# A change to a kernel

A Trainium2 kernel in raw Bass. Each change is traced through the code before it is run; then its result is given, and at the end why.

## The inputs

From the reference program:

~~~python
kernel_name = 'mk_gnn_preln_d1_gnn_r8_5211be'
_drawn_inputs = setup_inputs
def setup_inputs(seed: int=0):
    np.random.seed(seed)
    _w = jnp.asarray
    def _rec_inputs():
        import jax
        import jax.numpy as jnp
        _gk = jax.random.key(seed)
        x = -0.000202 + 1 * jax.random.normal(jax.random.fold_in(_gk, 1), (12500, 64), jnp.float32)
        src = jax.random.randint(jax.random.fold_in(_gk, 2), (400000,), 0, 12500, jnp.int32)
        dst = jax.random.randint(jax.random.fold_in(_gk, 3), (400000,), 0, 12500, jnp.int32)
        _o = jnp.argsort(dst, stable=True)
        src = src[_o]
        dst = dst[_o]
        edge_weight1 = 9.9816e-05 + 0.999782 * jax.random.normal(jax.random.fold_in(_gk, 12), (400000, 1), jnp.float32)
        return (x, src, dst, edge_weight1)
    x, src, dst, edge_weight1 = _rec_inputs()
    def _L0_gnn_setup():
        import jax, jax.numpy as jnp
        import numpy as np
        N = 12500
        E = 156250
        H = 64
        T = 2
        def _gru_cell(inp, h, Wih, bih, Whh, bhh):
            gi = inp @ Wih.T + bih
            gh = h @ Whh.T + bhh
            i_r, i_z, i_n = jnp.split(gi, 3, axis=1)
            h_r, h_z, h_n = jnp.split(gh, 3, axis=1)
            r = jax.nn.sigmoid(i_r + h_r)
            z = jax.nn.sigmoid(i_z + h_z)
            n = jnp.tanh(i_n + r * h_n)
            return (1.0 - z) * n + z * h
        key = jax.random.key(seed)
        ks = jax.random.split(key, 10)
        s = 0.1
        return {'x': jax.random.normal(ks[0], (N, H), dtype=jnp.float32), 'edge_index': jax.random.randint(ks[1], (2, E), 0, N, dtype=jnp.int64), 'edge_attr': jax.random.normal(ks[2], (E, 1), dtype=jnp.float32), 'msg_W': jax.random.normal(ks[3], (T, H, 2 * H + 1), dtype=jnp.float32) * s, 'msg_b': jax.random.normal(ks[4], (T, H), dtype=jnp.float32) * s, 'gru_Wih': jax.random.normal(ks[5], (T, 3 * H, H), dtype=jnp.float32) * s, 'gru_bih': jax.random.normal(ks[6], (T, 3 * H), dtype=jnp.float32) * s, 'gru_Whh': jax.random.normal(ks[7], (T, 3 * H, H), dtype=jnp.float32) * s, 'gru_bhh': jax.random.normal(ks[8], (T, 3 * H), dtype=jnp.float32) * s}
    _L0_gnn_all = _L0_gnn_setup()
    _L0_gnn_in = {k: v for k, v in _L0_gnn_all.items() if k in ('msg_W', 'msg_b', 'gru_Wih', 'gru_bih', 'gru_Whh', 'gru_bhh')}
    del _L0_gnn_all
    return {'x': x, 'src': src, 'dst': dst, 'edge_weight1': edge_weight1, 'L0_gnn_msg_W': _L0_gnn_in['msg_W'], 'L0_gnn_msg_b': _L0_gnn_in['msg_b'], 'L0_gnn_gru_Wih': _L0_gnn_in['gru_Wih'], 'L0_gnn_gru_bih': _L0_gnn_in['gru_bih'], 'L0_gnn_gru_Whh': _L0_gnn_in['gru_Whh'], 'L0_gnn_gru_bhh': _L0_gnn_in['gru_bhh']}
def setup_inputs(seed=0):
    import zlib
    import numpy as np
    out = dict(_drawn_inputs(seed))
    spreads = {}
    factors = {}
    for name, (base, spread) in spreads.items():
        noise = np.random.default_rng([zlib.crc32(name.encode()), seed]).standard_normal(out[name].shape)
        drawn = base * np.exp(spread * noise) if base else spread * noise
        out[name] = jnp.asarray(drawn.astype(out[name].dtype))
    for name, factor in factors.items():
        out[name] = (out[name] * factor).astype(out[name].dtype)
    return out
~~~

## The kernel

This version passes the check below. Parts that the changes do not touch are left out, as marked.

~~~python
from contextlib import ExitStack
import concourse.bass as bass
from concourse import mybir
P = 128
F32 = mybir.dt.float32
F16 = mybir.dt.float16
BF16 = mybir.dt.bfloat16
I32 = mybir.dt.int32
I16 = mybir.dt.int16
U8 = mybir.dt.uint8
ALU = mybir.AluOpType
ACT = mybir.ActivationFunctionType
AX = mybir.AxisListType
EPS = 1e-5
SLOTS = 64
F16_TOP = 60000.0
LO = 2048.0
UJ = 4
# ... lines 19 to 22 left out
HALVES = (slice(0, 64), slice(64, 128))
class Chain:
    def __init__(self, engine, sem):
        self.engine, self.sem, self.at = engine, sem, 0
# ... lines 27 to 30 left out
def wait(engine, sem, value):
    if not isinstance(value, int) or value > 0:
        engine.wait_ge(sem, value)
def past(i, n):
    return not isinstance(i, int) or i >= n
def in_pairs(engine, n, body):
    for i in range(min(PEELED, n)):
        body(i, i % 2, i // 2)
    if n // 2 > PEELED // 2:
        with engine.Fori(PEELED // 2, n // 2) as i:
            body(2 * i, 0, i)
            body(2 * i + 1, 1, i)
    if n % 2 and n > PEELED:
        body(n - 1, 0, n // 2)
# ... lines 45 to 47 left out
        q, at, reach = 1 << (n - 1).bit_length() - 1, 0, run
# ... lines 49 to 72 left out
def along(t, n):
    return t.rearrange("p (a o) -> p a o", o=1).broadcast_to([t.shape[0], t.shape[1], n])
def across(t, n):
    return t.rearrange("p (o b) -> p o b", o=1).broadcast_to([t.shape[0], n, t.shape[1]])
def build(nc, x, src, dst, attr, msg_W, msg_b, Wih, bih, Whh, bhh, out):
    N, H = x.shape
    E = src.shape[0]
    ROUNDS = msg_W.shape[0]
    NT = -(-N // P)
    NP = NT * P
    TAIL = N - (NT - 1) * P
    ET = E // P
    C = P
# ... lines 86 to 88 left out
    NU = -(-J // UJ)
# ... lines 90 to 93 left out
    HA = H + 2
    G = 3 * H
# ... lines 96 to 98 left out
    SUM_AT, TURN_AT, GATES_AT, SIGMOID_AT, TANH_AT = [min(k, NU - 2) for k in (3, 6, 9, 12, 1)]
    def units_of(q):
        return range(q * UQ, min(q * UQ + UQ, NU))
    with ExitStack() as ctx:
# ... lines 103 to 106 left out
        def sb(name, shape, dt=F32, scope=ctx):
            return scope.enter_context(nc.sbuf_tensor(fresh(name), shape, dt))
        def ps(name, shape, dt=F32, scope=ctx):
            return scope.enter_context(nc.psum_tensor(fresh(name), shape, dt))
        def sem(name):
            return ctx.enter_context(nc.semaphore(name))
        path_sems = {}
        def path_sem(name):
            if name not in path_sems:
                path_sems[name] = sem(name)
            return path_sems[name]
        def dram(name, shape, dt=F32):
            return nc.dram_tensor(name, shape, dt, kind="Internal").ap()
        def gru_buffers(scope):
# ... lines 121 to 126 stand in the diff
        lanes_dram = dram("lanes_dram", [NT, C * SLOTS], F16)
        sorted_dram = dram("sorted_dram", [C * SORTED + SLOTS, 2])
        h = sb("h", [P, NT, HA])
        ident = sb("ident", [P, P])
# ... lines 131 to 134 left out
        def plain(ins):
# ... lines 136 to 145 stand in the diff
        first = sb("first", [1, C], I32)
        spans = sb("spans", [1, C], I32)
# ... lines 148 to 156 left out
        turned = sem("turned")
# ... lines 158 to 164 left out
        rest_ready = sem("rest_ready")
# ... lines 166 to 171 left out
        tile_base = sb("tile_base", [P, NT], scope=pairs_scope)
# ... lines 173 to 178 stand in the diff
        src_in = sem("src_in")
        beyond = sb("beyond", [P, EW], BF16, scope=sort_scope)
        tile_step_i = sb("tile_step_i", [P, NT], I32, scope=sort_scope)
# ... lines 182 to 199 left out
        iota_i = sb("iota_i", [P, P], I32, scope=prep_scope)
# ... lines 201 to 204 left out
        with nc.Block() as block:
# ... lines 206 to 282 left out
            def _(dve):
                step = Chain(dve, dve_own)
                rows = h[:, :, 0:H]
# ... lines 286 to 292 left out
                nc.vector.tensor_scalar(below[:], tile_step_i[:], -1.0, 0.5, ALU.mult, ALU.add).then_inc(below_ready, 1)
                nc.vector.tensor_scalar(tile_base[:], tile_step_i[:], float(P), None, ALU.mult)
# ... lines 295 to 301 stand in the diff
                step(nc.vector.tensor_tensor(rows, rows, per_row(mean), ALU.subtract))
                step(nc.vector.tensor_tensor(wide, rows, rows, ALU.mult))
                step(nc.vector.tensor_reduce(total[:], wide, AX.X, ALU.add))
                nc.vector.tensor_scalar(var[:], total[:], 1.0 / H, EPS, ALU.mult, ALU.add).then_inc(var_ready, 1)
# ... lines 306 to 329 left out
        first_row = sb("first_row", [1, C], scope=sort_scope)
# ... lines 331 to 346 left out
        first_known = sem("first_known")
# ... lines 348 to 384 left out
        with nc.Block() as block:
            @block.gpsimd
# ... lines 387 to 392 stand in the diff
                sp.wait_ge(low_ready, 1)
# ... lines 394 to 399 stand in the diff
                    sp.dma_start(rows_now[:, bass.ds(c, 1), :].rearrange("p o f -> p (o f)"),
                                 parts_dram[0][bass.ds(at, P), :]).then_inc(windows_in, 16)
# ... lines 402 to 404 left out
            def _(te):
# ... lines 406 to 408 left out
            def _(act):
# ... lines 410 to 454 left out
            def _(dve):
                step = Chain(dve, dve_edges)
# ... lines 457 to 464 left out
                nc.vector.memset(planes[:, 0, EW:], float(1 << 22)).then_inc(keys_ready, 1)
                nc.vector.memset(planes[:, 1, EW:], 0.0).then_inc(vals_ready, 1)
                nc.vector.memset(limits[:, 0:1], -float(P - 1)).then_inc(limits_ready, 1)
                nc.vector.memset(limits[:, 1:2], -F16_TOP).then_inc(limits_ready, 1)
                dve.wait_ge(first_turned, 1)
                step(nc.vector.tensor_copy(first_row[:], ps_first[0:1, 0:C]))
                step(nc.vector.tensor_copy(first[:], first_row[:]))
                step(nc.vector.tensor_scalar(first_row[:], first_row[:], float(2 * P - 1), None, ALU.add))
                step(nc.vector.tensor_copy(spans[:], first_row[:]))
                nc.vector.tensor_scalar(spans[:], spans[:], 7, None, ALU.arith_shift_right).then_inc(first_known, 1)
                dve.wait_ge(keys_ready, 2)
                dve.wait_ge(vals_ready, 2)
                for n, before, blocks, run, (low, high, low_val, high_val) in steps():
                    swap = packed(wrong[n % 2], blocks, run)
                    wait(dve, lows_back, before)
                    wait(dve, swapped, before)
# ... lines 481 to 639 left out
        def only(bind, path):
            def bound(program):
                @bind
                def _(engine):
                    taken = engine.value_load(misfit[0:1, 0:1], min_val=0, max_val=1)
                    with engine.If(taken < 1 if path == TENSOR_PATH else taken > 0):
# ... lines 646 to 652 stand in the diff
            more = r + 1 < ROUNDS
            ring = NU if r == 0 else 4
# ... lines 655 to 682 stand in the diff
            def fetch_lanes(engine, s):
                for q in range(NQ):
                    wait(engine, dst1_ready, (s - 1) * NQ + q + 1)
# ... lines 686 to 691 left out
            with nc.Block() as block:
                @only(block.sync, TENSOR_PATH)
                def _(sp):
                    if not more:
                        def body(s, b, half):
                            fetch_lanes(sp, s)
                            if not past(s, 1):
                                with nc.allow_non_contiguous_dma(reason="rows of nodes"):
                                    sp.dma_start(x_rows[:, 0:NT - 1, :],
                                                 x[0:(NT - 1) * P, :].rearrange("(t p) f -> p t f", p=P)).then_inc(x_in, 16)
                                sp.dma_start(x_rows[0:TAIL, NT - 1, :], x[(NT - 1) * P:N, :]).then_inc(x_in, 16)
                        in_pairs(sp, NT, body)
                        return
                    with sp.Fori(0, C) as c:
                        at = sp.value_load(first[0:1, bass.ds(c, 1)], min_val=0, max_val=NP - P)
                        span = sp.value_load(spans[0:1, bass.ds(c, 1)], min_val=1, max_val=NT)
                        sp.wait_ge(new_stored, 16 * span)
                        sp.dma_start(rows_of[(r + 1) % 2][:, bass.ds(c, 1), :].rearrange("p o f -> p (o f)"),
                                     parts_dram[(r + 1) % 2][bass.ds(at, P), :]).then_inc(next_in, 16)
# ... lines 711 to 750 stand in the diff
                        q = u // UQ
                        if u % UQ == 0:
                            te.wait_ge(dst1_ready, s * NQ + q + 1)
                        wait(te, rows_ready, s * NU + u - 3)
                        for k, j in enumerate(pairs_of(u)):
                            for half in range(2):
                                c = 2 * j + half
                                if c < C:
                                    last = nc.tensor.matmul(
# ... lines 760 to 763 left out
                    def scatter(s, u, b):
# ... lines 765 to 770 left out
                        for k, j in enumerate(pairs_of(u)):
                            hot = src1[q][:, u - q * UQ, :, k]
                            row = rows[:, u % ring, k, :]
                            for at in HALVES:
                                last = nc.tensor.matmul(ps_sum[b][at, 0:width], hot[:, at], row,
# ... lines 776 to 794 stand in the diff
                        for u in range(NU):
                            gather(s, u)
                            if u >= LAG:
                                scatter(s, u - LAG, b)
                            elif later_tile:
                                scatter(s - 1, NU - LAG + u, 1 - b)
# ... lines 801 to 812 stand in the diff
                        act.wait_ge(gathered, s * NU + u + 1)
                        wait(act, scattered, s * NU + u - ring + 1)
# ... lines 815 to 818 left out
                    def take_sum(k, b):
                        act.wait_ge(scattered, (k + 1) * NU)
                        if r == 0:
# ... lines 822 to 838 stand in the diff
                        for u in range(NU):
                            take(s, u)
# ... lines 841 to 858 stand in the diff
                        n = min((q + 1) * QC, 2 * J) - q * QC
                        dve.wait_ge(lanes_in[q], 16 * s + 16)
                        wait(dve, gathered, done_with(s, q))
# ... lines 862 to 870 left out
                        nc.vector.tensor_tensor(src1[q][:, 0:len(units)],
                                                iota_units[:].rearrange("p (o l) k -> p o l k", o=1)
                                                .broadcast_to([P, len(units), P, UJ]),
                                                src_lane[:, bass.ds(s, 1), units[0] * UJ:(units[-1] + 1) * UJ]
# ... lines 875 to 914 stand in the diff
                        nc.vector.memset(rows[:, :, :, 2 * H + 2:2 * H + 3], 1.0).then_inc(ones_ready, 1)
# ... lines 916 to 941 stand in the diff
            attr_sb = sb("attr_sb", [P, ET], scope=scope)
# ... lines 943 to 947 left out
            before = sb("before", [P, HA], scope=scope)
            after = sb("after", [P, HA], scope=scope)
            same = sb("same", [P, P], scope=scope)
            dup = sb("dup", [P, P], scope=scope)
            ndup = sb("ndup", [P, 1], scope=scope)
# ... lines 953 to 958 stand in the diff
            ps_gates = [ps(f"ps_gates{b}", [P, 512], scope=scope) for b in range(2)]
            edges_in = path_sem(f"edges_in_{r}")
            stored = path_sem(f"stored_{r}")
# ... lines 962 to 971 left out
            with nc.Block() as block:
                @only(block.sync, GENERAL_PATH)
                def _(sp):
# ... lines 975 to 1006 left out
                    def body(i):
                        te.wait_ge(now_ready, 3 * i + 3)
                        nc.tensor.transpose(ps_a[:, 0:P], srcf[:].broadcast_to([P, P]), ident[:]).then_inc(srcT_ready, 1)
                        te.wait_ge(put_ready, i + 1)
                        te.wait_ge(h_got, 16 * i + 16)
                        nc.tensor.matmul(ps_b[:, 0:HA], same[:], payload[:], start=True, stop=True).then_inc(group_sum, 1)
# ... lines 1013 to 1016 left out
                def _(dve):
                    dve.wait_ge(edges_in, 48)
                    nc.vector.memset(payload[:, HA - 1:HA], 1.0)
                    def body(i):
# ... lines 1021 to 1040 left out
                        nc.vector.tensor_tensor(after[:], before[:], ps_b[:, 0:HA], ALU.add).then_inc(after_ready, 1)
                        nc.vector.tensor_copy(ndup[:], ndup[:]).then_inc(dve_edge, 1)
                    body(0)
# ... lines 1044 to 1052 stand in the diff
            tn_ready = path_sem(f"tn_ready_{r}")
            cand_ready = path_sem(f"cand_ready_{r}")
            h_new = path_sem(f"h_new_{r}")
            dve_gru = path_sem(f"dve_gru_{r}")
# ... lines 1057 to 1068 stand in the diff
                        nc.tensor.transpose(ps_T[0:HA, P:2 * P], hcur[b][:], ident[:])
# ... lines 1070 to 1077 stand in the diff
                def _(act):
                    def body(k, b, half):
                        act.wait_ge(T_turned, k + 1)
                        wait(act, gates_ready, 2 * half)
                        nc.scalar.activation(sumT[b][0:H, :], ps_T[0:H, 0:P], ACT.Copy).then_inc(T_ready, 1)
                        nc.scalar.activation(hT[b][:], ps_T[0:HA, P:2 * P], ACT.Copy).then_inc(T_ready, 1)
                        act.wait_ge(gi_ready, k + 1)
                        nc.scalar.activation(rz[b][:], gi[b][:, 0:2 * H], ACT.Sigmoid).then_inc(rz_ready, 1)
                        act.wait_ge(tn_ready, k + 1)
                        nc.scalar.activation(cand[b][:], tn[b][:], ACT.Tanh).then_inc(cand_ready, 1)
                    in_pairs(act, NT, body)
                @only(block.vector, GENERAL_PATH)
                def _(dve):
                    def body(k, b, half):
# ... lines 1092 to 1121 left out
        windows_scope.close()
# ... lines 1123 to 1131 stand in the diff
            def _(sp):
                with nc.allow_non_contiguous_dma(reason="rows of nodes"):
                    sp.dma_start(wide[:, 0:NT - 1, :], x[0:(NT - 1) * P, :].rearrange("(t p) f -> p t f", p=P)).then_inc(x_again, 16)
# ... lines 1135 to 1140 left out
            def _(dve):
# ... lines 1142 to 1162 left out
~~~

## The check

Each version is built for the chip and then run in the instruction-level simulator with its race detector on. The run must end, and the outputs must be finite and agree with the reference within bounds. A version can fail by a data race, a semaphore race, a deadlock, NaN or inf, wrong values, a read of memory that it has not written, or a refusal by the build. The simulator fills memory that was never written with NaN and refuses most reads of bytes that still belong to an earlier tile. The race detector takes semaphore waits and drains, with what follows from them, as order. Queue order serves between TensorE's matmuls and transposes, except in the row-tile case below; on another engine it does not order a compute instruction's write after an earlier compute instruction's read, whatever the distance. It also counts as data races, when nothing orders them, two engines on one PSUM bank and 32-partition quadrant, reads included; two matmuls from different row tiles of one tiling mode into one bank and quadrant; and two Pool instructions in which different Q7 cores both read or both write the same 16 partitions, the cores being counted from each operand's start partition. A wait on an engine's compute instruction covers its earlier compute instructions. Most reads of SBUF or PSUM bytes last written under another tensor's name are refused, padding included.

## Change 1, to the kernel above

~~~diff
--- before.py
+++ after.py
@@ -121,6 +121,8 @@
             return [[sb(f"{name}{b}", shape, scope=scope) for b in range(2)] for name, shape in
                     (("hcur", [P, HA]), ("sumT", [P, P]), ("hT", [HA, P]), ("gi", [P, G]), ("rz", [P, 2 * H]),
                      ("tn", [P, H]), ("cand", [P, H]))]
+        w_node_dram = dram("w_node_dram", [HA, ROUNDS, 4 * H + G])
+        w_sum_dram = dram("w_sum_dram", [H, ROUNDS, G])
         h_dram = dram("h_dram", [NP, H])
         sums_dram = dram("sums_dram", [NP, HA])
         parts_dram = [dram(f"parts_dram{b}", [NP, 2 * H], F16) for b in range(2)]
@@ -136,10 +138,13 @@
             return ins.wait_op(begun, 1, "sem-ge")
         zeros = sb("zeros", [P, HA])
         pick = sb("pick", [HA, 2])
-        w_sum = sb("w_sum", [P, ROUNDS, G])
-        w_node = sb("w_node", [HA, ROUNDS, 4 * H + G])
-        iota = sb("iota", [P, P], F16)
-        degree = sb("degree", [P, NT])
+        w_first = sb("w_first", [P, ROUNDS, 4 * H])
+        w_second = sb("w_second", [P, ROUNDS, 4 * H])
+        weights_zero = sem("weights_zero")
+        weights_in = sem("weights_in")
+        ident_low = sb("ident_low", [P, P])
+        iota_units = sb("iota_units", [P, P, UJ], F16)
+        edge_sums = sb("edge_sums", [P, NT, 2])
         src_lane = sb("src_lane", [P, NT, JP], F16)
         attr_slot = sb("attr_slot", [P, NT, JP])
         rows_now = sb("rows_now", [P, C, 2 * H], F16)
@@ -173,6 +178,8 @@
         planes = sb("planes", [P, 2, SORTED + 448], scope=pairs_scope)
         late = sb("late", [P, 2, SORTED], scope=pairs_scope)
         sort_scope = ctx.enter_context(ExitStack())
+        w_sum = sb("w_sum", [P, ROUNDS, G], scope=sort_scope)
+        w_node = sb("w_node", [HA, ROUNDS, 4 * H + G], scope=sort_scope)
         src_i = sb("src_i", [P, EW], I32, scope=sort_scope)
         dst_i = sb("dst_i", [P, SORTED], I32, scope=sort_scope)
         lane_f, attr_in = late[:, 0, 0:EW], late[:, 1, 0:EW]
@@ -295,7 +302,7 @@
                 nc.vector.memset(balance[:, 0:1], float(EW))
                 nc.vector.memset(balance[:, NT:NT + 1], -float(EW))
                 dve.wait_ge(rows_in, 32)
-                nc.vector.tensor_copy(iota[:], iota_i[:])
+                nc.vector.tensor_copy(iota_units[:], along(iota_i[:], UJ))
                 nc.vector.tensor_copy(lane_no[:], lane_no_i[:]).then_inc(begun, 1)
                 step(nc.vector.tensor_reduce(total[:], rows, AX.X, ALU.add))
                 step(nc.vector.tensor_scalar(mean[:], total[:], 1.0 / H, None, ALU.mult))
@@ -387,6 +394,12 @@
             def _(pool):
                 pool.wait_ge(high_ready, 1)
                 nc.gpsimd.tensor_tensor(rest, h[:, :, 0:H], parts[:, :, 0:H], ALU.subtract).then_inc(rest_ready, 1)
+                pool.wait_ge(rest_ready, 1)
+                nc.gpsimd.memset(w_first[:], 0.0).then_inc(weights_zero, 1)
+                pool.wait_ge(weights_zero, 1)
+                nc.gpsimd.memset(w_second[:], 0.0).then_inc(weights_zero, 1)
+                pool.wait_ge(weights_zero, 2)
+                nc.gpsimd.tensor_scalar(ident_low[:], ident[:], 1.0 / LO, None, ALU.mult)
             @block.sync
             def _(sp):
                 sp.dma_start(sorted_dram[C * SORTED:, :], zeros[0:SLOTS, 0:2]).then_inc(pads_out, 16)
@@ -394,6 +407,17 @@
                 with nc.allow_non_contiguous_dma(reason="rows of nodes"):
                     sp.dma_start(parts_dram[0].rearrange("(t p) f -> p t f", p=P), parts).then_inc(parts_out, 16)
                 sp.wait_ge(parts_out, 16)
+                sp.wait_ge(weights_zero, 2)
+                with nc.allow_non_contiguous_dma(reason="rows of weights"):
+                    for to, at in ((w_first[0:H, :, 0:G], w_sum[0:H, :, :]),
+                                   (w_first[H:2 * H, :, :], w_node[0:H, :, 0:4 * H]),
+                                   (w_second[0:H, :, 0:G], w_node[0:H, :, 4 * H:4 * H + G]),
+                                   (w_second[H:H + 1, :, :], w_node[H:H + 1, :, 0:4 * H]),
+                                   (w_second[H + 1:H + 2, :, 0:G], w_node[H + 1:HA, :, 4 * H:4 * H + G]),
+                                   (w_second[H + 2:H + 3, :, :], w_node[H + 1:HA, :, 0:4 * H]),
+                                   (w_node_dram, w_node[:]), (w_sum_dram, w_sum[0:H, :, :])):
+                        sp.dma_start(to, at).then_inc(weights_in, 16)
+                sp.wait_ge(weights_in, 16 * 8)
                 sp.wait_ge(first_known, 1)
                 with sp.Fori(0, C) as c:
                     at = sp.value_load(first[0:1, bass.ds(c, 1)], min_val=0, max_val=NP - P)
@@ -646,7 +670,9 @@
                         program(engine)
             return bound
         def sums_round(r, scope):
-            hcur, sumT, hT, gi, rz, tn, cand = gru_buffers(scope)
+            copied, extras, scaled, turned_now = [[sb(f"{name}{b}", [P, n], scope=scope) for b in range(2)] for name, n in
+                                          (("copied", H), ("extras", H), ("scaled", H), ("turned_now", 2 * P))]
+            rz, tn, cand = [sb(name, [P, 2, n], scope=scope) for name, n in (("rz", 2 * H), ("tn", H), ("cand", H))]
             lanes = [sb(f"lanes{q}", [P, QC * SLOTS], F16, scope=scope) for q in range(NQ)]
             dst1 = [sb(f"dst1{q}", [P, QC * SLOTS], F16, scope=scope) for q in range(NQ)]
             src1 = [sb(f"src1{q}", [P, UQ, P, UJ], F16, scope=scope) for q in range(NQ)]
@@ -655,28 +681,27 @@
             width = 2 * H + 4 if r == 0 else 2 * H
             rows = sb("rows", [P, ring, UJ, width], F16, scope=scope)
             x_rows = attr_slot[:].rearrange("p s j -> p (s j)")[:, 0:NT * H].rearrange("p (t f) -> p t f", t=NT)
-            out_rows = [sb(f"out_rows{b}", [P, H], scope=scope) for b in range(0 if more else 2)]
-            new_parts = [sb(f"new_parts{b}", [P, 2 * H], F16, scope=scope) for b in range(2 if more else 0)]
             if more:
-                new_rest = sb("new_rest", [P, H], scope=scope)
+                new_parts = sb("new_parts", [P, 2, 2 * H], F16, scope=scope)
+                new_rest = sb("new_rest", [P, 2, H], scope=scope)
+            else:
+                out_rows = sb("out_rows", [P, 2, H], scope=scope)
             ps_rows = [ps(f"ps_rows{b}", [P, 512], scope=scope) for b in range(4)]
-            iota_units = sb("iota_units", [P, P, UJ], F16, scope=scope)
             sums = [sb(f"sums{b}", [P, width], scope=scope) for b in range(2)]
             ps_sum = [ps(f"ps_sum{b}", [P, 512], scope=scope) for b in range(2)]
             ps_T = ps("ps_T2", [P, 512], scope=scope)
             ps_gates = ps("ps_gates", [P, 512], scope=scope)
-            names = ("rows_zero", "dst1_ready", "src1_ready", "gathered", "rows_ready", "scattered",
-                     "sum_ready", "sumT_ready", "attr_sum", "cur_ready", "turned", "hT_ready", "gates_ready", "gi_half", "gi_ready",
+            names = ("rows_zero", "dst1_ready", "src1_ready", "gathered", "rows_ready", "scattered", "sum_ready", "attr_sum",
+                     "extras_zero", "extras_ready", "scaled_ready", "copied_ready", "turned", "T_ready", "gates_ready",
                      "rz_ready", "tn_half", "tn_ready", "cand_ready", "mixed", "h_new", "ones_ready")
-            (rows_zero, dst1_ready, src1_ready, gathered, rows_ready, scattered,
-             sum_ready, sumT_ready, attr_sum, cur_ready, turned, hT_ready, gates_ready, gi_half, gi_ready,
-             rz_ready, tn_half, tn_ready, cand_ready, mixed, h_new, ones_ready) = [path_sem(f"{n}_{r}") for n in names]
+            (rows_zero, dst1_ready, src1_ready, gathered, rows_ready, scattered, sum_ready, attr_sum,
+             extras_zero, extras_ready, scaled_ready, copied_ready, turned, T_ready, gates_ready,
+             rz_ready, tn_half, tn_ready, cand_ready, mixed, h_new, ones_ready) = [path_sem(f"{n}_{r}") if more or n not in ("attr_sum", "ones_ready") else None for n in names]
             lanes_in = [path_sem(f"lanes_in{r}_{q}") for q in range(NQ)]
             new_own = path_sem(f"new_own{r}") if more else None
             new_low = path_sem(f"new_low{r}") if more else None
             new_stored = path_sem(f"new_stored{r}") if more else None
             next_in = path_sem(f"next_in{r}") if more else None
-            iota_ready = path_sem(f"iota_ready{r}")
             x_in = None if more else path_sem(f"x_in{r}")
             out_ready = None if more else path_sem(f"out_ready{r}")
             out_stored = None if more else path_sem(f"out_stored{r}")
@@ -711,40 +736,53 @@
                     sp.wait_ge(next_in, 16 * C)
                 @only(block.gpsimd, TENSOR_PATH)
                 def _(pool):
-                    def put_out(k, b, half, n=P):
-                        pool.wait_ge(h_new, k + 1)
-                        wait(pool, out_stored, 16 * k)
-                        plain(nc.gpsimd.tensor_tensor(out_rows[b][0:n, :], x_rows[0:n, bass.ds(k, 1), :].rearrange("p o f -> p (o f)"),
-                                                      h[0:n, bass.ds(k, 1), 0:H].rearrange("p o f -> p (o f)"),
-                                                      ALU.add)).then_inc(out_ready, 1)
-                        pool.wait_ge(out_ready, k + 1)
-                        plain(pool.dma_start(out[bass.ds(k * P, n), :], out_rows[b][0:n, :])).then_inc(out_stored, 16)
+                    def two(t, p):
+                        return t[:, bass.ds(2 * p, 2), 0:H]
+                    def copy_now(k, b):
+                        wait(pool, turned, k - 1)
+                        plain(nc.gpsimd.tensor_copy(copied[b][:], h[:, bass.ds(k, 1), 0:H].rearrange("p o f -> p (o f)"))).then_inc(copied_ready, 1)
+                    def put_out(p):
+                        pool.wait_ge(h_new, p + 1)
+                        wait(pool, out_stored, 32 * p)
+                        plain(nc.gpsimd.tensor_tensor(out_rows[:], two(x_rows, p), two(h, p), ALU.add)).then_inc(out_ready, 1)
+                        pool.wait_ge(out_ready, p + 1)
+                        for i in range(2):
+                            n = TAIL if isinstance(p, int) and 2 * p + i == NT - 1 else P
+                            plain(pool.dma_start(out[bass.ds((2 * p + i) * P, n), :], out_rows[0:n, i, :])).then_inc(out_stored, 16)
                     if not more:
-                        pool.wait_ge(x_in, 32)
-                        in_pairs(pool, NT - 1, put_out)
-                        put_out(NT - 1, (NT - 1) % 2, 0, TAIL)
+                        def body(s, b, half):
+                            copy_now(s, b)
+                            if b == 0 and past(s, 4):
+                                if not past(s, 5):
+                                    pool.wait_ge(x_in, 32)
+                                put_out(half - 2)
+                        in_pairs(pool, NT, body)
+                        for p in range(NT // 2 - 2, NT // 2):
+                            put_out(p)
                         pool.wait_ge(out_stored, 16 * NT)
                         return
-                    def store_rows(k, b):
-                        pool.wait_ge(h_new, k + 1)
-                        wait(pool, new_stored, 16 * k)
-                        now = h[:, bass.ds(k, 1), 0:H].rearrange("p o f -> p (o f)")
-                        plain(nc.gpsimd.tensor_copy(new_parts[b][:, 0:H], now)).then_inc(new_own, 1)
-                        pool.wait_ge(new_own, 2 * k + 1)
-                        wait(pool, new_low, k)
-                        plain(nc.gpsimd.tensor_tensor(new_rest[:], now, new_parts[b][:, 0:H], ALU.subtract)).then_inc(new_own, 1)
-                        pool.wait_ge(new_own, 2 * k + 2)
-                        plain(nc.gpsimd.tensor_scalar(new_parts[b][:, H:2 * H], new_rest[:], LO, None, ALU.mult)).then_inc(new_low, 1)
-                        pool.wait_ge(new_low, k + 1)
-                        plain(pool.dma_start(parts_dram[(r + 1) % 2][bass.ds(k * P, P), :], new_parts[b][:])).then_inc(new_stored, 16)
+                    def store_rows(p):
+                        pool.wait_ge(h_new, p + 1)
+                        wait(pool, new_stored, 32 * p)
+                        plain(nc.gpsimd.tensor_copy(new_parts[:, :, 0:H], two(h, p))).then_inc(new_own, 1)
+                        pool.wait_ge(new_own, 2 * p + 1)
+                        plain(nc.gpsimd.tensor_tensor(new_rest[:], two(h, p), new_parts[:, :, 0:H], ALU.subtract)).then_inc(new_own, 1)
+                        pool.wait_ge(new_own, 2 * p + 2)
+                        plain(nc.gpsimd.tensor_scalar(new_parts[:, :, H:2 * H], new_rest[:], LO, None, ALU.mult)).then_inc(new_low, 1)
+                        pool.wait_ge(new_low, p + 1)
+                        for i in range(2):
+                            plain(pool.dma_start(parts_dram[(r + 1) % 2][bass.ds((2 * p + i) * P, P), :],
+                                                 new_parts[:, i, :])).then_inc(new_stored, 16)
                     def body(s, b, half):
                         fetch_lanes(pool, s)
-                        if past(s, 3):
-                            store_rows(s - 3, 1 - b)
-                    in_pairs(pool, NT - 1, body)
-                    body(NT - 1, (NT - 1) % 2, (NT - 1) // 2)
-                    for k in range(NT - 3, NT):
-                        store_rows(k, k % 2)
+                        if past(s, 1):
+                            copy_now(s - 1, 1 - b)
+                        if b == 0 and past(s, 4):
+                            store_rows(half - 2)
+                    in_pairs(pool, NT, body)
+                    copy_now(NT - 1, (NT - 1) % 2)
+                    for p in range(NT // 2 - 2, NT // 2):
+                        store_rows(p)
                 @only(block.tensor, TENSOR_PATH)
                 def _(te):
                     def gather(s, u):
@@ -776,19 +814,29 @@
                                                         start=(j == 0), stop=(j == J - 1))
                         last.then_inc(scattered, 1)
                     def turn(k, b):
-                        te.wait_ge(cur_ready, k + 1)
-                        wait(te, hT_ready, k)
+                        te.wait_ge(copied_ready, k + 1)
+                        te.wait_ge(extras_ready, k + 1)
+                        te.wait_ge(scaled_ready, k + 1)
                         te.wait_ge(sum_ready, k + 1)
-                        wait(te, sumT_ready, k)
-                        nc.tensor.transpose(ps_T[:, P:2 * P], sums[b][:, 0:P], ident[:])
-                        nc.tensor.transpose(ps_T[0:HA, 0:P], hcur[b][:], ident[:]).then_inc(turned, 1)
-                    def gates(k, b):
-                        te.wait_ge(hT_ready, k + 1)
-                        te.wait_ge(sumT_ready, k + 1)
-                        wait(te, tn_ready, k)
-                        nc.tensor.matmul(ps_gates[:, 0:4 * H + G], hT[b][:], w_node[:, r, :], start=True, stop=False)
-                        nc.tensor.matmul(ps_gates[:, 0:G], sumT[b][:], w_sum[:, r, :], start=False,
-                                         stop=True).then_inc(gates_ready, 1)
+                        wait(te, T_ready, k)
+                        low, high = HALVES
+                        nc.tensor.matmul(ps_T[low, 0:P], sums[b][:, 0:H], ident[:], start=True, stop=False)
+                        nc.tensor.matmul(ps_T[high, 0:P], copied[b][:], ident[:], start=True, stop=True)
+                        nc.tensor.matmul(ps_T[low, 0:P], sums[b][:, H:2 * H], ident_low[:], start=False, stop=True)
+                        nc.tensor.matmul(ps_T[high, P:2 * P], extras[b][:], ident[:], start=True, stop=True)
+                        nc.tensor.matmul(ps_T[low, P:2 * P], scaled[b][:], ident[:], start=True, stop=True).then_inc(turned, 1)
+                    def gates(k, b, half):
+                        te.wait_ge(T_ready, k + 1)
+                        if b == 0:
+                            wait(te, tn_ready, half)
+                            wait(te, rz_ready, half)
+                        to = slice(4 * H * b, 4 * H * b + 4 * H)
+                        for at in HALVES:
+                            nc.tensor.matmul(ps_gates[at, to], turned_now[b][:, at], w_first[:, r, :], start=True, stop=False)
+                        for at in HALVES:
+                            last = nc.tensor.matmul(ps_gates[at, to], turned_now[b][:, P + at.start:P + at.stop], w_second[:, r, :],
+                                                    start=False, stop=True)
+                        last.then_inc(gates_ready, 1)
                     te.wait_ge(rows_zero, 1)
                     def body(s, b, half):
                         later_tile = past(s, 1)
@@ -801,12 +849,12 @@
                             if later_tile and u == TURN_AT:
                                 turn(s - 1, 1 - b)
                             if later_tile and u == GATES_AT:
-                                gates(s - 1, 1 - b)
+                                gates(s - 1, 1 - b, half - 1 if b == 0 else half)
                     in_pairs(te, NT, body)
                     for u in range(NU - LAG, NU):
                         scatter(NT - 1, u, (NT - 1) % 2)
                     turn(NT - 1, (NT - 1) % 2)
-                    gates(NT - 1, (NT - 1) % 2)
+                    gates(NT - 1, (NT - 1) % 2, (NT - 1) // 2)
                 @only(block.scalar, TENSOR_PATH)
                 def _(act):
                     def take(s, u):
@@ -822,17 +870,19 @@
                             wait(act, attr_sum, 2 * (k - 1))
                         wait(act, turned, k - 1)
                         nc.scalar.activation(sums[b][:], ps_sum[b][:, 0:width], ACT.Copy).then_inc(sum_ready, 1)
-                    def take_hT(k, b):
+                    def take_turned(k, b):
                         act.wait_ge(turned, k + 1)
-                        nc.scalar.activation(hT[b][:], ps_T[0:HA, 0:P], ACT.Copy).then_inc(hT_ready, 1)
                         wait(act, gates_ready, k - 1)
-                        nc.scalar.activation(sumT[b][:], ps_T[:, P:2 * P], ACT.Copy).then_inc(sumT_ready, 1)
-                    def sigmoids(k, b):
-                        act.wait_ge(gi_ready, k + 1)
-                        nc.scalar.activation(rz[b][:], gi[b][:, 0:2 * H], ACT.Sigmoid).then_inc(rz_ready, 1)
-                    def tanhs(k, b):
-                        act.wait_ge(tn_ready, k + 1)
-                        nc.scalar.activation(cand[b][:], tn[b][:], ACT.Tanh).then_inc(cand_ready, 1)
+                        nc.scalar.activation(turned_now[b][:], ps_T[:, 0:2 * P], ACT.Copy).then_inc(T_ready, 1)
+                    gates_of = ps_gates[:].rearrange("p (i c) -> p i c", i=2)
+                    def sigmoids(p):
+                        act.wait_ge(gates_ready, 2 * p + 2)
+                        wait(act, h_new, p)
+                        nc.scalar.activation(rz[:], gates_of[:, :, 0:2 * H], ACT.Sigmoid).then_inc(rz_ready, 1)
+                    def tanhs(p):
+                        act.wait_ge(tn_ready, p + 1)
+                        wait(act, h_new, p)
+                        nc.scalar.activation(cand[:], tn[:], ACT.Tanh).then_inc(cand_ready, 1)
                     act.wait_ge(rows_zero, 1)
                     def body(s, b, half):
                         one_back = past(s, 1)
@@ -841,18 +891,17 @@
                             if one_back and u == SUM_AT:
                                 take_sum(s - 1, 1 - b)
                             if one_back and u == TURN_AT + 1:
-                                take_hT(s - 1, 1 - b)
-                            if one_back and u == SIGMOID_AT:
-                                sigmoids(s - 1, 1 - b)
-                            if past(s, 2) and u == TANH_AT:
-                                tanhs(s - 2, b)
+                                take_turned(s - 1, 1 - b)
+                            if b == 0 and past(s, 2) and u == SIGMOID_AT:
+                                sigmoids(half - 1)
+                            if b == 1 and past(s, 3) and u == TANH_AT:
+                                tanhs(half - 1)
                     in_pairs(act, NT, body)
                     b = (NT - 1) % 2
-                    tanhs(NT - 2, 1 - b)
                     take_sum(NT - 1, b)
-                    take_hT(NT - 1, b)
-                    sigmoids(NT - 1, b)
-                    tanhs(NT - 1, b)
+                    take_turned(NT - 1, b)
+                    sigmoids(NT // 2 - 1)
+                    tanhs(NT // 2 - 1)
                 @only(block.vector, TENSOR_PATH)
                 def _(dve):
                     def one_hots(s, q):
@@ -875,40 +924,40 @@
                                                 .rearrange("p (o l) (u k) -> p (o u) l k", l=1, k=UJ)
                                                 .broadcast_to([P, len(units), P, UJ]),
                                                 ALU.is_equal).then_inc(src1_ready, 1)
-                    def current(k, b):
+                    def node_sums(k, b):
+                        both = edge_sums[:, bass.ds(k, 1), :].rearrange("p o f -> p (o f)")
                         if r == 0:
                             dve.wait_ge(sum_ready, k + 1)
-                            nc.vector.scalar_tensor_tensor(out=h[:, bass.ds(k, 1), H:H + 1].rearrange("p o f -> p (o f)"),
-                                                           in0=sums[b][:, P + 1:P + 2], scalar=1.0 / LO,
+                            nc.vector.scalar_tensor_tensor(out=both[:, 0:1], in0=sums[b][:, P + 1:P + 2], scalar=1.0 / LO,
                                                            in1=sums[b][:, P:P + 1], op0=ALU.mult,
                                                            op1=ALU.add).then_inc(attr_sum, 1)
-                            plain(nc.vector.tensor_copy(degree[:, bass.ds(k, 1)], sums[b][:, P + 2:P + 3])).then_inc(attr_sum, 1)
+                            plain(nc.vector.tensor_copy(both[:, 1:2], sums[b][:, P + 2:P + 3])).then_inc(attr_sum, 1)
                             dve.wait_ge(attr_sum, 2 * k + 2)
                         wait(dve, turned, k - 1)
-                        plain(nc.vector.tensor_copy(hcur[b][:].rearrange("p (o f) -> p o f", o=1),
-                                                    h[:, bass.ds(k, 1), :])).then_inc(cur_ready, 1)
-                    def gate_inputs(k, b):
-                        dve.wait_ge(gates_ready, k + 1)
-                        nc.vector.tensor_copy(gi[b][:], ps_gates[:, 0:G]).then_inc(gi_half, 1)
-                        dve.wait_ge(gi_half, k + 1)
-                        nc.vector.scalar_tensor_tensor(out=gi[b][:], in0=ps_gates[:, 4 * H:4 * H + G],
-                                                       scalar=degree[:, bass.ds(k, 1)], in1=gi[b][:],
-                                                       op0=ALU.mult, op1=ALU.add).then_inc(gi_ready, 1)
-                    def tanh_inputs(k, b):
-                        dve.wait_ge(rz_ready, k + 1)
-                        nc.vector.tensor_tensor(tn[b][:], rz[b][:, 0:H], ps_gates[:, G:4 * H], ALU.mult).then_inc(tn_half, 1)
-                        dve.wait_ge(tn_half, k + 1)
-                        nc.vector.tensor_tensor(tn[b][:], tn[b][:], gi[b][:, 2 * H:G], ALU.add).then_inc(tn_ready, 1)
-                    def mix(k, b):
-                        dve.wait_ge(cand_ready, k + 1)
-                        nc.vector.tensor_tensor(tn[b][:], hcur[b][:, 0:H], cand[b][:], ALU.subtract).then_inc(mixed, 1)
-                        dve.wait_ge(mixed, 2 * k + 1)
-                        nc.vector.tensor_tensor(tn[b][:], tn[b][:], rz[b][:, H:2 * H], ALU.mult).then_inc(mixed, 1)
-                        dve.wait_ge(mixed, 2 * k + 2)
-                        nc.vector.tensor_tensor(h[:, bass.ds(k, 1), 0:H], tn[b][:].rearrange("p (o f) -> p o f", o=1),
-                                                cand[b][:].rearrange("p (o f) -> p o f", o=1), ALU.add).then_inc(h_new, 1)
-                    nc.vector.tensor_copy(iota_units[:], along(iota[:], UJ)).then_inc(iota_ready, 1)
-                    dve.wait_ge(iota_ready, 1)
+                        plain(nc.vector.tensor_scalar(scaled[b][:], h[:, bass.ds(k, 1), 0:H].rearrange("p o f -> p (o f)"),
+                                                      both[:, 1:2], None, ALU.mult)).then_inc(scaled_ready, 1)
+                        plain(nc.vector.tensor_copy(extras[b][:, 0:2], both)).then_inc(extras_ready, 1)
+                    gates_of = ps_gates[:].rearrange("p (i c) -> p i c", i=2)
+                    def tanh_inputs(p):
+                        dve.wait_ge(rz_ready, p + 1)
+                        wait(dve, cand_ready, p)
+                        nc.vector.tensor_tensor(tn[:], rz[:, :, 0:H], gates_of[:, :, G:4 * H], ALU.mult).then_inc(tn_half, 1)
+                        dve.wait_ge(tn_half, p + 1)
+                        nc.vector.tensor_tensor(tn[:], tn[:], gates_of[:, :, 2 * H:G], ALU.add).then_inc(tn_ready, 1)
+                    def mix(p):
+                        dve.wait_ge(cand_ready, p + 1)
+                        now = h[:, bass.ds(2 * p, 2), 0:H]
+                        plain(nc.vector.tensor_tensor(tn[:], now, cand[:], ALU.subtract)).then_inc(mixed, 1)
+                        dve.wait_ge(mixed, 2 * p + 1)
+                        nc.vector.tensor_tensor(tn[:], tn[:], rz[:, :, H:2 * H], ALU.mult).then_inc(mixed, 1)
+                        dve.wait_ge(mixed, 2 * p + 2)
+                        plain(nc.vector.tensor_tensor(now, tn[:], cand[:], ALU.add)).then_inc(h_new, 1)
+                    for b in range(2):
+                        nc.vector.memset(extras[b][:], 0.0).then_inc(extras_zero, 1)
+                    dve.wait_ge(extras_zero, 2)
+                    for b in range(2):
+                        nc.vector.memset(extras[b][:, 2:3], 1.0).then_inc(extras_zero, 1)
+                    dve.wait_ge(extras_zero, 4)
                     nc.vector.memset(rows[:], 0.0).then_inc(rows_zero, 1)
                     if r == 0:
                         dve.wait_ge(rows_zero, 1)
@@ -916,26 +965,20 @@
                         dve.wait_ge(ones_ready, 1)
                     def body(s, b, half):
                         one_hots(s, 0)
-                        if past(s, 2):
-                            tanh_inputs(s - 2, b)
+                        if b == 1 and past(s, 3):
+                            tanh_inputs(half - 1)
                         one_hots(s, 1)
-                        if past(s, 2):
-                            mix(s - 2, b)
+                        if b == 1 and past(s, 3):
+                            mix(half - 1)
                         if past(s, 1):
-                            current(s - 1, 1 - b)
+                            node_sums(s - 1, 1 - b)
                         one_hots(s, 2)
                         one_hots(s, 3)
-                        if past(s, 1):
-                            gate_inputs(s - 1, 1 - b)
                     in_pairs(dve, NT, body)
-                    b = (NT - 1) % 2
-                    tanh_inputs(NT - 2, 1 - b)
-                    mix(NT - 2, 1 - b)
-                    current(NT - 1, b)
-                    gate_inputs(NT - 1, b)
-                    tanh_inputs(NT - 1, b)
-                    mix(NT - 1, b)
-                    dve.wait_ge(h_new, NT)
+                    node_sums(NT - 1, (NT - 1) % 2)
+                    tanh_inputs(NT // 2 - 1)
+                    mix(NT // 2 - 1)
+                    dve.wait_ge(h_new, NT // 2)
         def general_round(r, scope):
             src_sb = sb("src_sb", [P, ET], I32, scope=scope)
             dst_sb = sb("dst_sb", [P, ET], I32, scope=scope)
@@ -953,6 +996,9 @@
             putf = sb("putf", [P, 1], scope=scope)
             sums = [sb(f"sums{b}", [P, HA], scope=scope) for b in range(2)]
             hcur, sumT, hT, gi, rz, tn, cand = gru_buffers(scope)
+            w_node_r = sb("w_node_r", [HA, 4 * H + G], scope=scope)
+            w_sum_r = sb("w_sum_r", [H, G], scope=scope)
+            weights_back = path_sem(f"weights_back_{r}")
             ps_a = ps("ps_a", [P, 512], scope=scope)
             ps_b = ps("ps_b", [P, 512], scope=scope)
             ps_T = ps("ps_T", [P, 2 * P], scope=scope)
@@ -1044,9 +1090,9 @@
                     with dve.Fori(1, ET) as i:
                         body(i)
             sums_got = [path_sem(f"sums_got{r}_{b}") for b in range(2)]
-            cur_ready = path_sem(f"cur_ready_{r}")
+            cur_ready = path_sem(f"copied_ready_{r}")
             T_turned = path_sem(f"turned_{r}")
-            T_ready = path_sem(f"hT_ready_{r}")
+            T_ready = path_sem(f"T_ready_{r}")
             gates_ready = path_sem(f"gates_ready_{r}")
             gi_ready = path_sem(f"gi_ready_{r}")
             rz_ready = path_sem(f"rz_ready_{r}")
@@ -1057,12 +1103,16 @@
             with nc.Block() as block:
                 @only(block.sync, GENERAL_PATH)
                 def _(sp):
+                    with nc.allow_non_contiguous_dma(reason="rows of weights"):
+                        sp.dma_start(w_node_r[:], w_node_dram[:, r, :]).then_inc(weights_back, 16)
+                        sp.dma_start(w_sum_r[:], w_sum_dram[:, r, :]).then_inc(weights_back, 16)
                     def body(k, b, half):
                         wait(sp, h_new, 2 * half)
                         sp.dma_start(sums[b][:], sums_dram[bass.ds(k * P, P), :]).then_inc(sums_got[b], 16)
                     in_pairs(sp, NT, body)
                 @only(block.tensor, GENERAL_PATH)
                 def _(te):
+                    te.wait_ge(weights_back, 32)
                     def body(k, b, half):
                         te.wait_ge(cur_ready, k + 1)
                         wait(te, T_ready, 2 * k)
@@ -1070,8 +1120,8 @@
                         nc.tensor.transpose(ps_T[0:H, 0:P], sums[b][:, 0:H], ident[:]).then_inc(T_turned, 1)
                         te.wait_ge(T_ready, 2 * k + 2)
                         wait(te, h_new, 2 * half)
-                        nc.tensor.matmul(ps_gates[b][:, 0:4 * H + G], hT[b][:], w_node[:, r, :], start=True, stop=False)
-                        nc.tensor.matmul(ps_gates[b][:, 0:G], sumT[b][0:H, :], w_sum[0:H, r, :], start=False,
+                        nc.tensor.matmul(ps_gates[b][:, 0:4 * H + G], hT[b][:], w_node_r[:], start=True, stop=False)
+                        nc.tensor.matmul(ps_gates[b][:, 0:G], sumT[b][0:H, :], w_sum_r[:], start=False,
                                          stop=True).then_inc(gates_ready, 1)
                     in_pairs(te, NT, body)
                 @only(block.scalar, GENERAL_PATH)
@@ -1123,9 +1173,9 @@
         for r in range(ROUNDS):
             with ExitStack() as scope:
                 general_round(r, scope)
-        x_again = sem("x_again")
-        added = sem("added")
-        result = sem("result")
+        x_again = path_sem(f"x_in{ROUNDS - 1}")
+        added = path_sem(f"out_ready{ROUNDS - 1}")
+        result = path_sem(f"out_stored{ROUNDS - 1}")
         wide = sb("wide_again", [P, NT, H])
         with nc.Block() as block:
             @only(block.sync, GENERAL_PATH)
~~~

### Trace

1. The diff in order:
 - DRAM `w_node_dram` and `w_sum_dram` are added.
 - `w_first`, `w_second`, `ident_low`, `iota_units`, `edge_sums` and semaphores `weights_zero`, `weights_in` are added. `w_sum` and `w_node` move into `sort_scope`.
 - `iota_units` is filled from `iota_i`.
 - Pool zeroes the two weight buffers and scales the identity.
 - SP sends eight DMAs from the old weights.
 - `sums_round` gets per-tile `copied`, `extras`, `scaled`, `turned_now`. It gets single two-tile buffers `rz`, `tn`, `cand`, `new_parts`, `new_rest`, `out_rows`.
 - Pool fills `copied` tile by tile, and stores and outputs by pairs of tiles.
 - TensorE `turn` and `gates` use 64-row halves of `ps_T` and `ps_gates`.
 - ACT and DVE do sigmoid, tanh and mix by pairs.
 - The general path reloads its weights and renames semaphores, and the final block reuses path semaphores.

2. Sizes: N = 12500 and H = 64, so NT = 98, TAIL = 84, HA = 66, G = 192, 4H+G = 448, C = 128. NT is even, so there are 49 pairs.

3. Weights. Are rows defined before use? Both memsets precede the DMAs through `sp.wait_ge(weights_zero, 2)`. Eight DMAs add 128, and `sp.wait_ge(weights_in, 16 * 8)` asks for all of them. Each row agrees: sums with `w_sum`, h with `w_node[0:H]`, scaled h with columns 256:448, and extras columns 0, 1, 2 with rows 64, 65, 66 of `w_second`. The remaining rows are zero and `extras` is zeroed. Closed, except that the old attr-times-degree entry is on unprinted lines.

4. `turn`. Do the starts spoil the low accumulation in `ps_T`? The low group starts at columns 0:128, the high half starts in other quadrants, and then the low half gets its second matmul with `start=False`. The start at low columns 128:256 comes after that. The Trainium skill's PSUM page says a first matmul clears bits over the bank in the quadrants it writes, and leaves data. The finished sums survive.

5. `gates`. For b = 0 columns 0:256 are written, for b = 1 columns 256:512, in one bank. A start for b = 1 clears only the bits of a finished group. ACT reads after `gates_ready` 2p+2, DVE after `rz_ready` p+1, and the next even tile waits for `tn_ready` and `rz_ready` at half = p. No engine shares the bank at once.

6. Single `tn`, `rz`, `cand`. Can `tanh_inputs(p)` overwrite `tn` while `mix(p-1)` still reads it, since DVE order does not help? `tanh_inputs(p)` waits `rz_ready` p+1, and `sigmoids(p)` waits `h_new` p, which the last instruction of `mix(p-1)` raises. The same wait protects `rz`, and `tanhs` has its own for `cand`. For p = 0 there is no earlier use.

7. Pair schedule. At s = 1, `gates(0)` runs; at s = 2, `gates(1)` and then `sigmoids(0)`; at s = 3, `tanh_inputs(0)`, `tanhs(0)` and `mix(0)`. At s = 97, `mix(47)`, and the tail does `mix(48)`, so `h_new` ends at 49 as waited. ACT at s = 3, u = 1 blocks on DVE's tanh inputs, which follow `one_hots(3, 0)`; TensorE's gathers need only that one-hot. No cycle appears in the printed lines.

8. `copied`, `scaled`, `extras`. Tile k waits `turned` k-1, which means tile k-2, the previous user of buffer b, has been turned. The read of `h` by Pool precedes `copied_ready`, then `turned`, `gates_ready`, `cand_ready`, and only then the write by `mix`. Ordered.

9. `put_out`. For p = 48 the add covers 128 partitions, while x fills only 84 of tile 97. The others keep `attr_slot` bytes under the same tensor, and only 84 rows are stored. Whether all those bytes were written lies in unprinted lines. The wait `x_in` 32 is emitted only where s is the Python integer 4; that needs PEELED above 4, and its value is unprinted. No verdict rests on it.

10. `store_rows(p)`, round 0. Before, each tile waited `new_stored` 16*k, so one store was in flight. Now one wait, `wait(pool, new_stored, 32 * p)`, is followed by two DMAs:
`plain(pool.dma_start(parts_dram[(r + 1) % 2][bass.ds((2 * p + i) * P, P), :], new_parts[:, i, :])).then_inc(new_stored, 16)`.
Nothing stands between tile 2p and tile 2p+1. Pool's own reuse is sound: at 32*p all 2p issued stores have landed, and with them `new_rest` and `new_parts` are free.

11. Who else waits on `new_stored`? SP in the same block, in lines the diff leaves alone: `span = sp.value_load(spans[...], min_val=1, max_val=NT)`, `sp.wait_ge(new_stored, 16 * span)`, then a load from `parts_dram[(r + 1) % 2][bass.ds(at, P), :]`. Can span be odd? `spans` is (first + 255) >> 7. For first = 0 it is 1; for first = 300, 4; for first = 200, 3. The 128 windows start across about 12500 sorted destinations, so odd spans occur many times.

12. Run span = 3. At p = 1 the count starts at 32 and tiles 2 and 3 are both in flight, each adding 16. SP waits for 48. That can be met by all of tile 2's increments, all of tile 3's, or some of each. The load starting at row 200 reads rows 200 to 327, thus tile 2 (rows 256 to 383), which may not have landed. The Trainium skill's DMA page says two DMAs in flight that share one semaphore let the wait pass before the earlier one has landed, and that one queue does not order completions. Does another wait close it? SP has only this one before the load; `new_low` and `new_own` are not waited on by SP. Middle trip span = 49 waits for 784, between 768 and 800: the same. At the end span = 97 waits 1552, between 1536 and 1568: the same. Even spans ask for whole pairs and are sound.

13. Remaining: `out_stored` is waited only at 32*p and at 1568 = 16*98, whole pairs, so no such partial wait there. `weights_back` 32 covers both its loads. The final block's shared names belong to paths of which one runs.

14. Weighing. The accumulation changes close by the placing of their starts and the single-buffer changes by their waits; the hidden PEELED and `attr_slot` lines are possible faults only. The firm finding is the intermediate wait on `new_stored`, which two unordered stores can satisfy for each odd span. Its stale DRAM read follows from the same wait. The forecast is a semaphore race in round 0 on the tensor path.

Verdict before the run: it fails with a semaphore race (chance of passing: 10 in 100).

### Result

The version failed with a semaphore race.

~~~text
SemaphoreRace: SP (I-10558) waits for semaphore $194 new_stored0 >= 16, which can be met by Pool (I-3166) (incremented it to 16) and also by Pool (I-3173) (incremented it to 32): on hardware the wait may pass after either.
~~~

## Trying a fix

Steps 10 to 12 found this. SP's wait `new_stored0 >= 16` is span 1 at p = 0; Pool's I-3166 and I-3173 are pair stores in flight together, raising the count to 16 and 32. Restoring a wait between them orders every odd count and leaves `spans` and SP unchanged.

~~~diff
--- before.py
+++ after.py
@@ -772,4 +772,5 @@
                         pool.wait_ge(new_low, p + 1)
                         for i in range(2):
+                            wait(pool, new_stored, 32 * p + 16 * i)
                             plain(pool.dma_start(parts_dram[(r + 1) % 2][bass.ds((2 * p + i) * P, P), :],
                                                  new_parts[:, i, :])).then_inc(new_stored, 16)
~~~

The second store of a pair is issued only once the count is 32p + 16, so each multiple of 16 names one landed prefix of tiles. Pool waits only for its own issued store, so no cycle arises. The pairwise arithmetic stays. The main risk is a fault in round 1 that the first one hid, above all the `x_in` wait, which is emitted only where `s` is the integer 4 and so rests on the unprinted `PEELED`. Chance of passing: 77 in 100.

The patched version failed with a semaphore race.

~~~text
SemaphoreRace: The program ends on core 0 but no engine of the core is ordered after these semaphore increments. Wait for each on core 0 before the program ends (a plain Pool drain also waits for Pool's own DMAs):
  semaphore $220 x_in1: SP (I-6204) (incremented it to 32)
~~~

### A second try, on top of the first

The first fault is gone, and the message now names another that it hid. In round 1 SP's I-6204, one of the two DMAs into `x_rows`, raises `x_in1` to 32, and no engine is ordered after it when the program ends. The only printed tensor-path wait sits under `past(s, 4)` and `not past(s, 5)`, so it is emitted only if `s` is the Python integer 4. `past` returns true for a register, so if `PEELED` is 4, as the message makes likely, tile 4 already runs in the `Fori` and the wait is never emitted. Change 1 moved it there. A repair can emit it once before any `put_out`. Before `in_pairs`, where it stood before the change, it depends on no peeling count and also orders the loads before the adds.

~~~diff
--- before.py
+++ after.py
@@ -751,9 +751,8 @@
                             plain(pool.dma_start(out[bass.ds((2 * p + i) * P, n), :], out_rows[0:n, i, :])).then_inc(out_stored, 16)
                     if not more:
+                        pool.wait_ge(x_in, 32)
                         def body(s, b, half):
                             copy_now(s, b)
                             if b == 0 and past(s, 4):
-                                if not past(s, 5):
-                                    pool.wait_ge(x_in, 32)
                                 put_out(half - 2)
                         in_pairs(pool, NT, body)
~~~

Pool now waits for both x loads on every build of round 1, so the increments are ordered before the end and before each add. SP issues those loads in its first tile, after lane fetches whose printed waits there are for counts of zero or less, so no cycle is expected. What remains is the last pair's add over all 128 partitions of `x_rows`, which rests on unprinted writes to `attr_slot`, and any further hidden fault. Chance of passing: 84 in 100.

The patched version passed the check.

The pass confirms the two waits together. The first alone already removed the `new_stored0` message; the `x_in` wait was run only with it. This cures both faults. It gives up the overlap of a pair's two stores, and for i = 0 repeats the wait at the head of `store_rows`. The pass does not settle that `PEELED` is 4, which the second try guessed as likely, and the patched version was not run on a chip.

## Why change 1 failed

A count that lies between two stores in flight on one semaphore names neither. The rule is in the message and in the Trainium skill's DMA page, which reports stale data observed on trn2. A chip could load stale rows here (not run). Before the change, `wait(pool, new_stored, 16 * k)` before each tile kept one store in flight.

The second fault has its own rule: a DMA's increment needs some engine ordered after it before the program ends. The message of the second run asks for such a wait. A wait placed under a test that only a Python integer can meet, as `not past(s, 5)` is, is never emitted if the loop has made the index a register by then. Before the change, the `x_in` wait stood ahead of `in_pairs`, under no such test. Without it no engine was ordered after the increment of `x_in1` to 32 when the program ended.

The trace in hindsight. Steps 10 to 12 decided the first fault, and their numbers hold: 48 lies between 32 and 64, 784 between 768 and 800, 1552 between 1536 and 1568. The message shows the simplest case.

Step 9 raised the second fault in its `x_in` doubt and set it aside, and step 14 kept it as a possible fault only. The second run shows that the wait was not there. Together with step 9's condition this puts PEELED at 4 or less, and `put_out(half - 2)` would get a negative pair below 4, so 4 is likely.

Step 7 is false in "TensorE's gathers need only that one-hot": the gather also has `wait(te, rows_ready, s * NU + u - 3)`. No cycle follows, since `tanh_inputs` waits on `rz_ready` and `cand_ready`, which ACT has raised by then.

Step 5 is off by one in "at half = p": the even tile after pair p is tile 2p+2, whose half is p + 1, so it waits for `tn_ready` and `rz_ready` at p + 1. Its conclusion stands, because that count is reached only after pair p's reads.

Step 11's many odd spans are an estimate.

To carry over. When stores that were issued one at a time become two in flight on one semaphore, check every other waiter on that semaphore for thresholds that fall between the pair, including thresholds computed at run time. When a wait moves under a test on a loop index, check whether the index is still an integer there and, if it is a register, whether the test still lets the wait be emitted.
